# A change to a kernel

A Trainium2 kernel in Tile for eight cores. Each change is traced through the code before it is run; then its result is given, and at the end why.

## The inputs

From the reference program:

~~~python
kernel_name = 'mk_prb_d1_jaxref_r8_80b134'
~~~

The reference program's inputs, by name, type and shape, before any split over the cores:

~~~text
L0_attn_x: bfloat16 [4, 1024, 128]
L0_attn_wq: bfloat16 [128, 128]
L0_attn_bq: bfloat16 [128]
L0_attn_wk: bfloat16 [128, 128]
L0_attn_bk: bfloat16 [128]
L0_attn_wv: bfloat16 [128, 128]
L0_attn_bv: bfloat16 [128]
L0_attn_wo: bfloat16 [128, 128]
L0_attn_bo: bfloat16 [128]
L0_ffn_norm_scale: bfloat16 [128]
L0_ffn_gate_w: bfloat16 [32, 128]
L0_ffn_gate_b: bfloat16 [32]
L0_ffn_w1: bfloat16 [32, 256, 128]
L0_ffn_b1: bfloat16 [32, 256]
L0_ffn_w2: bfloat16 [32, 128, 128]
L0_ffn_b2: bfloat16 [32, 128]
~~~

## The kernel

This version passes the check below.

~~~python
import ml_dtypes
import numpy as np
from concourse import bass, mybir
F32 = mybir.dt.float32
BF = mybir.dt.bfloat16
FH = mybir.dt.float16
U16 = mybir.dt.uint16
I32 = mybir.dt.int32
ALU = mybir.AluOpType
ACT = mybir.ActivationFunctionType
AXX = mybir.AxisListType.X
NEG = -1e30
ALPHA = 1.702
SCMAX = float(7 * ALPHA / (1 + np.exp(-7 * ALPHA)))
EPS = 1e-5
R8 = ("core_a", "core_b", "hbm")
PAD = 512
NB = 63
def input_shard_spec():
    return {
        "L0_attn_x": (("core_a", "core_b"), None, None),
        "L0_ffn_w1": (R8, None, None),
        "L0_ffn_w2": (R8, None, None),
        "L0_ffn_b1": (R8, None),
    }
def constants():
    p = np.arange(128)[:, None]
    a = {}
    a["id"] = np.eye(128)
    a["cen"] = np.eye(128) - 1 / 128
    a["band"] = np.where(np.arange(130)[None, :] >= p + 2, 0, NEG)
    a["cf"] = np.where(p < 2, 1 / 128, 0) * np.ones((1, 128))
    b = {}
    b["tri"] = np.where(p < np.arange(128)[None, :], 1, 0)
    slot = lambda e: e % 4 * 8 + e // 4
    e = np.arange(32)
    on = lambda row: np.broadcast_to(row, (128, row.size))
    b["ioe"] = on(e)
    b["full"] = on(64 * (slot(e) + 1))
    b["basea"] = on(64 * slot(e))
    b["basex"] = on(64 * (31 - slot(e)))
    b["tri32"] = np.where((p < 32) & (slot(p % 32) < slot(e)[None, :]), 64, 0)
    b["perm"] = np.where((p < 32) & (slot(p % 32) == e[None, :]), 1, 0)
    b["ioc"] = on(64 * np.arange(1, 8))
    b["tok"] = np.repeat(np.arange(4) * 128 - 256 + p, 2, axis=1)
    b["iohi"] = on(128 * np.arange(32))
    b["iolo"] = on(np.arange(128))
    c = {}
    c["iotok"] = on(np.arange(512) - 256)
    c["sel"] = np.concatenate([np.where(p == q * 16 + np.arange(128)[None, :] % 16, 1, 0) for q in range(8)], axis=1)
    return a, b, c
def kernel(tc, ins, outs):
    nc = tc.nc
    V, S, G, T = nc.vector, nc.scalar, nc.gpsimd, nc.tensor
    g = lambda n: ins["L0_" + n]
    bf = ml_dtypes.bfloat16
    groups = constants()
    c_dram = [nc.inline_tensor(np.concatenate(list(k.values()), axis=1).astype(np.float32).astype(bf), f"c_{i}") for i, k in enumerate(groups)]
    rk = np.zeros((2, 3, 1024), np.float32)
    for h in range(2):
        rk[h, 0, :512] = 1
        rk[h, 1, 511] = 1
        rk[h, 0, 512:] = NEG * h
        rk[h, 1, 512] = NEG * (1 - h)
        rk[h, 2, 512:] = 1
    rk = rk[:, [2, 0, 1]]
    c_rk = nc.inline_tensor(rk.reshape(6, 1024).astype(bf), "c_rk")
    E = mybir.EngineType
    with tc.sbuf_pool(name="sb", bufs=1) as sb, tc.psum_pool(name="pw", bufs=2) as pw, tc.psum_pool(name="pm", bufs=3) as pm, tc.psum_pool(name="pa", bufs=1) as pa, tc.sbuf_pool(name="wk", bufs=3) as wk:
        t_ = lambda shape, dt, name: sb.tile(shape, dt, name=name)
        m_ = lambda shape, dt, name: pm.tile(shape, dt, name=name, tag="m")
        w_ = lambda shape, dt, name: pw.tile(shape, dt, name=name, tag="w")
        flat = lambda ap: ap.rearrange("p n f -> p (n f)")
        with tc.manual_schedule(engines={E.PE, E.Activation, E.DVE, E.Pool}):
            wup = t_([128, 512], BF, "wup")
            V.memset(wup[:], 0.0)
            warm = t_([128, 8], BF, "warm")
            wps = w_([128, 512], F32, "wps")
            for i in range(9):
                T.matmul(wps[:], lhsT=wup[:, 0:128], rhs=wup[:], start=True, stop=True)
            onesb = t_([128, 128], BF, "onesb")
            V.memset(onesb[:], 1.0)
            ones1 = onesb[0:1, :]
            bcc = t_([2, 1024], BF, "bcc")
            V.memset(bcc[:], 0.0)
            V.memset(bcc[:].rearrange("p (f t) -> p f t", t=2)[:, :, 1], 7.0)
            vt = t_([128, 8, 129], BF, "vt")
            V.memset(vt[:, :, 128:129], 1.0)
            rkt = t_([128, 1024], BF, "rkt")
            V.memset(rkt[:], 0.0)
            tT = t_([128, PAD + 512], BF, "tT")
            V.memset(tT[:, 0:PAD], 0.0)
            hh = nc.sync.partition_id() & 1
            x = g("attn_x")[0]
            xk = t_([128, 8, 128], BF, "xk")
            ct = [t_([128, sum(v.shape[1] for v in k.values())], BF, f"ct{i}") for i, k in enumerate(groups)]
            cv = {}
            for i, k in enumerate(groups):
                o = 0
                for n, v in k.items():
                    cv[n] = ct[i][:, o:o + v.shape[1]]
                    o += v.shape[1]
            wat = t_([128, 4, 128], BF, "wat")
            w1n = t_([128, 4, 2, 128], BF, "w1n")
            w2n = t_([128, 4, 128], BF, "w2n")
            ncol = t_([128, 1], BF, "ncol")
            gwn = t_([32, 128], BF, "gwn")
            bcol = t_([128, 2], BF, "bcol")
            gbb = t_([128, 32], BF, "gbb")
            bor = t_([1, 128], BF, "bor")
            b2n = t_([32, 128], BF, "b2n")
            wa = lambda i, n: (wat[:, i], g("attn_" + n)[:, :])
            nc.scalar.dma_start(out=ct[0][:], in_=c_dram[0][:, :])
            nc.scalar.dma_start(out=w1n[:], in_=g("ffn_w1").rearrange("e (p t) h -> p e t h", t=2))
            S.copy(out=warm[:], in_=wup[:, 0:8])
            nc.scalar.dma_start(out=bcc[0:1, :], in_=g("ffn_b1").rearrange("e f -> (e f)").unsqueeze(0))
            nc.scalar.dma_start(out=ct[1][:], in_=c_dram[1][:, :])
            for o, i in [(gwn[:], g("ffn_gate_w")[:, :]),
                         (ncol[:], g("ffn_norm_scale")[:].unsqueeze(1)),
                         (gbb[:], g("ffn_gate_b")[:].partition_broadcast(128)),
                         (bcol[:, 0:1], g("attn_bq")[:].unsqueeze(1)),
                         (bcol[:, 1:2], g("attn_bv")[:].unsqueeze(1))]:
                G.dma_start(out=o, in_=i)
            for o, i in [(xk[:, 0:4], x[bass.ds(hh * 512, 512), :].rearrange("(p n) d -> p n d", n=4)),
                         (w2n[:], g("ffn_w2").rearrange("e h f -> h e f")),
                         (xk[:, 4:8], x[bass.ds(512 - hh * 512, 512), :].rearrange("(p n) d -> p n d", n=4)),
                         wa(0, "wq"), wa(1, "wk"), wa(2, "wv"), wa(3, "wo"),
                         (rkt[0:3], c_rk[bass.ds(hh * 3, 3), :]),
                         (ct[2][:], c_dram[2][:, :]),
                         (bor[:], g("attn_bo")[:].unsqueeze(0)),
                         (b2n[:], g("ffn_b2")[:, :])]:
                nc.sync.dma_start(out=o, in_=i)
            idb = cv["id"]
            mhalf = t_([128, 4], F32, "mhalf")
            G.memset(mhalf[:], -0.5)
            x64 = t_([32, 1], F32, "x64")
            G.iota(x64[:], pattern=[[0, 1]], base=0, channel_multiplier=64, allow_small_or_imprecise_dtypes=True)
            U = [t_([128, 8, 192], BF, f"U{i}") for i in range(3)]
            V.memset(U[0][:], 0.0)
            acc = pa.tile([128, 4, 128], F32, name="acc")
            rt = flat(acc[:])
            st = t_([128, 8, 6], F32, "st")
            mv = t_([128, 8, 2], F32, "mv")
            ve = t_([128, 12], F32, "ve")
            rr = t_([128, 12], F32, "rr")
            nsc = t_([128, 1], F32, "nsc")
            r12 = rr[:, 4:8]
            def stats(i):
                V.bn_stats(out=st[:, i], in_=xk[:, i])
            def aggr(i):
                V.bn_aggr(out=mv[:, i], in_=st[:, i])
            def root(a):
                G.tensor_tensor(out=rr[:, a:a + 4], in0=ve[:, a:a + 4], in1=mhalf[:], op=ALU.pow)
            cenf = t_([128, 128], F32, "cenf")
            V.tensor_copy(out=cenf[:], in_=cv["cen"])
            for i in range(4):
                stats(i)
                if i:
                    aggr(i - 1)
            aggr(3)
            V.tensor_scalar(out=ve[:, 4:8], in0=mv[:, 0:4, 1], scalar1=1.0 + EPS, scalar2=EPS * EPS, op0=ALU.mult, op1=ALU.add)
            root(4)
            V.tensor_scalar(out=ve[:, 0:4], in0=mv[:, 0:4, 1], scalar1=EPS, scalar2=None, op0=ALU.add)
            root(0)
            V.tensor_copy(out=nsc[:], in_=ncol[:, 0:1])
            for i in range(4):
                T.matmul(acc[:, i], lhsT=xk[:, i], rhs=idb, start=True, stop=True)
            xT = t_([128, 512], BF, "xT")
            S.copy(out=xT[:], in_=rt)
            wt = w_([128, 8, 128], BF, "wt")
            for e in range(4):
                for k in range(2):
                    T.transpose(wt[:, e * 2 + k], w1n[:, e, k], idb)
            gtp = m_([128, 32], BF, "gtp")
            T.transpose(gtp[:], gwn[:], idb[0:32, 0:32])
            gs = t_([128, 32], F32, "gs")
            V.tensor_scalar(out=gs[:], in0=gtp[:], scalar1=nsc[:, 0:1], scalar2=None, op0=ALU.mult)
            wt2 = m_([128, 4, 128], BF, "wt2")
            for e in range(4):
                T.transpose(wt2[:, e], w2n[:, e], idb)
            T.matmul(rt[:, 0:32], lhsT=cenf[:], rhs=gs[:], start=True, stop=True)
            stats(4)
            stats(5)
            gwT = t_([128, 2, 32], BF, "gwT")
            V.tensor_copy(out=gwT[:, 0], in_=rt[:, 0:32])
            V.tensor_tensor(out=gwT[:, 1], in0=rt[:, 0:32], in1=gwT[:, 0], op=ALU.subtract)
            gbf = t_([128, 32], F32, "gbf")
            V.scalar_tensor_tensor(out=gbf[:], in0=cv["ioe"], scalar=-(2.0 ** -20), in1=gbb[:], op0=ALU.mult, op1=ALU.add)
            stats(6)
            stats(7)
            for i in range(4, 8):
                aggr(i)
            V.tensor_scalar(out=ve[:, 8:12], in0=mv[:, 4:8, 1], scalar1=EPS, scalar2=None, op0=ALU.add)
            root(8)
            ws = t_([128, 4, 2, 128], BF, "ws")
            mine = t_([128, 4, 3, 128], BF, "mine")
            W = t_([128, 4, 8, 384], BF, "W")
            for u in range(2):
                S.activation(out=ws[:, u * 2:u * 2 + 2].rearrange("p e k f -> p (e k) f"), in_=wt[:, u * 4:u * 4 + 4], func=ACT.Copy, scale=nsc[:, 0:1])
            S.copy(out=mine[:, :, 2], in_=wt2[:])
            bsv = bcc[:].rearrange("p (e f t) -> p e t f", e=4, t=2)
            cp = w_([128, 4, 2, 128], F32, "cp")
            for e in range(4):
                T.matmul(cp[:, e], lhsT=cv["cf"][0:2, :], rhs=bsv[:, e], start=(e % 2 == 0), stop=False)
            gps = acc[:, 1].rearrange("p (n e) -> p n e", n=4)
            def centre(u):
                T.matmul(cp[:, u * 2:u * 2 + 2], lhsT=cv["cen"], rhs=ws[:, u * 2:u * 2 + 2], start=False, stop=True)
                S.copy(out=mine[:, u * 2:u * 2 + 2, 0:2], in_=cp[:, u * 2:u * 2 + 2])
            centre(0)
            for i in range(4):
                for k in range(2):
                    T.matmul(gps[:, i], lhsT=xT[:, i * 128:(i + 1) * 128], rhs=gwT[:, k], start=(k == 0), stop=(k == 1))
            waT = t_([128, 3, 128], BF, "waT")
            AW = t_([128, 2, 128], BF, "AW")
            bqk = t_([128, 1], F32, "bqk")
            wap = m_([128, 3, 128], BF, "wap")
            for i in range(3):
                T.transpose(wap[:, i], wat[:, i], idb)
            centre(1)
            S.copy(out=waT[:], in_=wap[:])
            aps = m_([128, 512], F32, "aps")
            T.matmul(aps[:, 256:257], lhsT=waT[:, 1], rhs=bcol[:, 0:1], start=True, stop=True)
            T.matmul(aps[:, 0:128], lhsT=waT[:, 0], rhs=waT[:, 1], start=True, stop=True)
            T.matmul(aps[:, 128:256], lhsT=waT[:, 2], rhs=wat[:, 3], start=True, stop=True)
            S.activation(out=AW[:, 0], in_=aps[:, 0:128], func=ACT.Copy, scale=0.5 ** 0.5)
            S.activation(out=bqk[:], in_=aps[:, 256:257], func=ACT.Copy, scale=0.5 ** 0.5)
            S.copy(out=AW[:, 1], in_=aps[:, 128:256])
            with tc.collective(replica_groups=[list(range(8))], shared_outs=[W[:]], sems=4) as cc:
                for e in range(4):
                    cc.remote_dma_broadcast_einops(W[:, e], mine[:, e].rearrange("p k f -> p (k f)"), remote_sem=cc.sems[e], repeat="R p f -> S p R f")
                for e in range(4):
                    cc.wait_inc(cc.sems[e], 16, acquire=[W[:, e]])
            def spin(tile, n):
                for _ in range(n):
                    T.matmul(tile, lhsT=wup[:, 0:128], rhs=wup[:], start=True, stop=True)
            nb1 = t_([128, 8], F32, "nb1")
            xn = t_([128, 8, 128], BF, "xn")
            tb = t_([128, 4, 128], BF, "tb")
            o12 = t_([128, 4], F32, "o12")
            def shift(a):
                V.scalar_tensor_tensor(out=nb1[:, a:a + 4], in0=mv[:, a:a + 4, 0], scalar=-1.0, in1=rr[:, a * 2:a * 2 + 4], op0=ALU.mult, op1=ALU.mult)
            lg = t_([128, 4, 32], F32, "lg")
            V.tensor_tensor(out=lg[:], in0=gps, in1=r12.unsqueeze(2).to_broadcast([128, 4, 32]), op=ALU.mult)
            shift(0)
            V.tensor_tensor(out=lg[:], in0=lg[:], in1=gbf[:].unsqueeze(1).to_broadcast([128, 4, 32]), op=ALU.add)
            V.tensor_tensor(out=o12[:], in0=mv[:, 0:4, 0], in1=r12, op=ALU.mult)
            m8 = t_([128, 4, 8], F32, "m8")
            for i in range(4):
                V.max(out=m8[:, i], in_=lg[:, i])
            V.tensor_scalar(out=o12[:], in0=o12[:], scalar1=-1.0, scalar2=1.0, op0=ALU.mult, op1=ALU.add)
            for i in range(4):
                G.tensor_scalar(out=tb[:, i], in0=xk[:, i], scalar1=r12[:, i:i + 1], scalar2=o12[:, i:i + 1], op0=ALU.mult, op1=ALU.add)
            mk = t_([128, 4, 32], BF, "mk")
            V.tensor_tensor(out=mk[:], in0=lg[:], in1=m8[:, :, 3:4].to_broadcast([128, 4, 32]), op=ALU.is_ge)
            ex = t_([128, 4, 4], F32, "ex")
            V.tensor_tensor(out=ex[:], in0=m8[:, :, 0:4], in1=m8[:, :, 0:1].to_broadcast([128, 4, 4]), op=ALU.subtract)
            S.activation(out=ex[:], in_=ex[:], func=ACT.Exp)
            cnp = rt[0:32, 480:481]
            pop = acc[:, 2].rearrange("p (n e) -> p n e", n=4)
            xbp = acc[:, 0].rearrange("p (n e) -> p n e", n=4)
            for n in range(4):
                T.matmul(cnp, lhsT=mk[:, n], rhs=onesb[:, 0:1], start=(n == 0), stop=(n == 3))
            T.matmul(pop, lhsT=ones1, rhs=cv["basea"][0:1].unsqueeze(1).to_broadcast([1, 4, 32]), start=True, stop=False)
            T.matmul(pop, lhsT=cv["tri"], rhs=mk[:], start=False, stop=False)
            for k in range(3):
                T.matmul(pop[:, k + 1:4], lhsT=onesb[:], rhs=mk[:, k].unsqueeze(1).to_broadcast([128, 3 - k, 32]), start=False, stop=(k == 2))
            ei = t_([128, 4, 8], U16, "ei")
            for i in range(4):
                V.max_index(out=ei[:, i], in_max=m8[:, i], in_values=lg[:, i])
            OH = t_([128, 4, 4, 32], BF, "OH")
            shift(4)
            V.tensor_tensor(out=OH[:], in0=ei[:, :, 0:4].unsqueeze(3).to_broadcast([128, 4, 4, 32]), in1=cv["ioe"].unsqueeze(1).unsqueeze(1).to_broadcast([128, 4, 4, 32]), op=ALU.is_equal)
            cnt = t_([32, 2], F32, "cnt")
            V.tensor_copy(out=cnt[:, 0:1], in_=cnp)
            jk = t_([32, 32], F32, "jk")
            V.tensor_scalar(out=jk[:, 0:7], in0=cv["ioc"][0:32], scalar1=cnt[:, 0:1], scalar2=0.0, op0=ALU.is_lt, op1=ALU.add, accum_out=cnt[:, 1:2])
            ge = t_([128, 4, 32], F32, "ge")
            V.tensor_tensor(out=ge[:], in0=pop, in1=cv["full"].unsqueeze(1).to_broadcast([128, 4, 32]), op=ALU.is_ge)
            def norm(i):
                S.activation(out=xn[:, i], in_=xk[:, i], func=ACT.Identity, scale=rr[:, i + i // 4 * 4:i + i // 4 * 4 + 1], bias=nb1[:, i:i + 1])
            for i in range(8):
                norm(i)
            xnT = t_([128, 1024], BF, "xnT")
            xnp = m_([128, 8, 128], BF, "xnp")
            for i in range(4):
                T.transpose(xnp[:, i], xn[:, i], idb)
            S.copy(out=xnT[:, 0:512], in_=flat(xnp[:, 0:4]))
            ttp = m_([128, 4, 128], BF, "ttp")
            for i in range(4):
                T.transpose(ttp[:, i], tb[:, i], idb)
            S.copy(out=tT[:, PAD:PAD + 512], in_=flat(ttp[:]))
            tn = t_([32, 32], BF, "tn")
            V.tensor_scalar(out=tn[:], in0=cv["tri32"][0:32], scalar1=cnt[:, 1:2], scalar2=None, op0=ALU.mult)
            T.matmul(xbp, lhsT=ones1, rhs=cv["basex"][0:1].unsqueeze(1).to_broadcast([1, 4, 32]), start=True, stop=False)
            T.matmul(xbp, lhsT=onesb[0:32, :], rhs=tn[:].unsqueeze(1).to_broadcast([32, 4, 32]), start=False, stop=True)
            V.tensor_tensor(out=ge[:], in0=ge[:], in1=xbp, op=ALU.mult)
            zs = t_([128, 4], F32, "zs")
            V.reduce_sum(out=zs[:], in_=ex[:], axis=AXX)
            V.tensor_tensor(out=ge[:], in0=ge[:], in1=pop, op=ALU.add)
            rz = t_([128, 4], F32, "rz")
            V.reciprocal(out=rz[:], in_=zs[:])
            pk = t_([128, 4, 4, 32], F32, "pk")
            V.tensor_tensor(out=pk[:], in0=OH[:], in1=ge[:].unsqueeze(2).to_broadcast([128, 4, 4, 32]), op=ALU.mult)
            w2t = t_([128, 4, 4, 2], BF, "w2t")
            V.tensor_tensor(out=w2t[:], in0=ex[:].unsqueeze(3).to_broadcast([128, 4, 4, 2]), in1=rz[:].unsqueeze(2).unsqueeze(3).to_broadcast([128, 4, 4, 2]), op=ALU.mult)
            ps = t_([128, 16], F32, "ps")
            V.reduce_sum(out=ps[:], in_=pk[:].rearrange("p n k e -> p (n k) e"), axis=AXX)
            qp = m_([128, 512], F32, "qp")
            T.matmul(qp[:], lhsT=AW[:, 0], rhs=xnT[:, 0:512], start=True, stop=True)
            qT = t_([128, 512], BF, "qT")
            S.activation(out=qT[:], in_=qp[:], func=ACT.Identity, bias=bqk[:, 0:1])
            for i in range(4, 8):
                T.transpose(xnp[:, i], xn[:, i], idb)
            S.copy(out=xnT[:, 512:1024], in_=flat(xnp[:, 4:8]))
            xep = rt[0:32, 128:160]
            T.matmul(xep, lhsT=onesb[0:32, 0:32], rhs=tn[:], start=True, stop=True)
            eb = t_([32, 1], F32, "eb")
            ebb = t_([32, 1], BF, "ebb")
            lo2 = t_([128, 16, 2], BF, "lo2")
            hi2 = t_([128, 16, 2], BF, "hi2")
            pb = ps[:].unsqueeze(2).to_broadcast([128, 16, 2])
            rnd = t_([128, 16], F32, "rnd")
            V.tensor_scalar(out=rnd[:], in0=ps[:], scalar1=-63.5, scalar2=1.5 * 2.0 ** 30, op0=ALU.add, op1=ALU.add)
            V.tensor_scalar(out=jk[:], in0=xep, scalar1=x64[:], scalar2=-1.0, op0=ALU.is_le, op1=ALU.add, accum_out=eb[:])
            V.tensor_scalar(out=hi2[:], in0=rnd[:].unsqueeze(2).to_broadcast([128, 16, 2]), scalar1=-1.5 * 2.0 ** 30, scalar2=None, op0=ALU.add)
            V.tensor_copy(out=ebb[:], in_=eb[:])
            V.tensor_tensor(out=lo2[:], in0=pb, in1=hi2[:], op=ALU.subtract)
            off = lambda m, n: 0 if m - n >= 2 else (2 if m - n == -3 else 1)
            bq = lambda s: cv["band"][:, 2 - s:2 - s + 128]
            mx = t_([128, 8], F32, "mx")
            P = t_([128, 4, 1024], BF, "P")
            s0s = {}
            def score(n):
                s0 = w_([128, 1024], F32, "s0")
                ql = qT[:, n * 128:(n + 1) * 128]
                T.matmul(s0[:, 0:512], lhsT=ql, rhs=xnT[:, 0:512], start=True, stop=False)
                for m in range(4):
                    T.matmul(s0[:, m * 128:(m + 1) * 128], lhsT=idb, rhs=bq(off(m, n)), start=False, stop=(m == 3))
                T.matmul(s0[:, 512:1024], lhsT=ql, rhs=xnT[:, 512:1024], start=True, stop=False)
                T.matmul(s0[:, 512:1024], lhsT=rkt[:, n * 128:(n + 1) * 128], rhs=rkt[:, 512:1024], start=False, stop=True)
                s0s[n] = s0
            def top(n):
                V.reduce_max(out=mx[:, n:n + 1], in_=s0s[n][:], axis=AXX)
            def prob(n):
                V.tensor_scalar(out=mx[:, n + 4:n + 5], in0=mx[:, n:n + 1], scalar1=-0.125, scalar2=None, op0=ALU.mult)
                return S.activation(out=P[:, n], in_=s0s[n][:], func=ACT.Exp, scale=0.125, bias=mx[:, n + 4:n + 5])
            score(0)
            erp = rt[0:1, 160:192]
            T.matmul(erp, lhsT=ebb[:], rhs=idb[0:32, 0:32], start=True, stop=True)
            Hi = t_([128, 16, 32], BF, "Hi")
            HT = t_([128, 16, 64], BF, "HT")
            Lo = t_([128, 16, 128], BF, "Lo")
            two = lambda ap, n: ap.rearrange("p j (s t) -> p j s t", t=2)
            V.tensor_tensor(out=two(Hi[:], 16), in0=hi2[:].unsqueeze(2).to_broadcast([128, 16, 16, 2]), in1=cv["iohi"].rearrange("p (s t) -> p s t", t=2).unsqueeze(1).to_broadcast([128, 16, 16, 2]), op=ALU.is_equal)
            exm = t_([128, 4, 32], F32, "exm")
            G.tensor_tensor(out=exm[:], in0=lg[:], in1=m8[:, :, 0:1].to_broadcast([128, 4, 32]), op=ALU.subtract)
            G.tensor_tensor(out=HT[:, :, 32:64], in0=Hi[:], in1=w2t[:].rearrange("p n k t -> p (n k) t")[:, :, 0:1].to_broadcast([128, 16, 32]), op=ALU.mult)
            V.tensor_tensor(out=HT[:, :, 0:32].rearrange("p (n k) (s t) -> p n k s t", n=4, t=2), in0=Hi[:].rearrange("p (n k) (s t) -> p n k s t", n=4, t=2), in1=cv["tok"].rearrange("p (n t) -> p n t", t=2).unsqueeze(2).unsqueeze(2).to_broadcast([128, 4, 4, 16, 2]), op=ALU.mult)
            for h in range(2):
                s = slice(h * 8, h * 8 + 8)
                V.tensor_tensor(out=two(Lo[:, s], 8), in0=lo2[:, s].unsqueeze(2).to_broadcast([128, 8, 64, 2]), in1=cv["iolo"].rearrange("p (s t) -> p s t", t=2).unsqueeze(1).to_broadcast([128, 8, 64, 2]), op=ALU.is_equal)
            xo = t_([1, 32], I32, "xo")
            nop = V.tensor_scalar(out=xo[:], in0=erp, scalar1=384.0, scalar2=None, op0=ALU.mult)
            S.activation(out=exm[:], in_=exm[:], func=ACT.Exp)
            G.tensor_tensor(out=exm[:], in0=exm[:], in1=mk[:], op=ALU.mult)
            comb = t_([128, 4, 32], BF, "comb")
            G.tensor_tensor(out=comb[:], in0=exm[:], in1=rz[:].unsqueeze(2).to_broadcast([128, 4, 32]), op=ALU.mult)
            lt = m_([128, 320], F32, "lt")
            lp = lt[:, 0:64]
            ip = lt[:, 64:320].rearrange("p (q h) -> p q h", q=8)
            for j in range(16):
                T.matmul(lp, lhsT=Lo[:, j], rhs=HT[:, j], start=(j == 0), stop=(j == 15))
            tkb = t_([128, 32], BF, "tkb")
            S.copy(out=tkb[:], in_=lp[:, 0:32])
            tw = t_([128, 64], F32, "tw")
            S.copy(out=tw[:], in_=lp)
            for q in range(8):
                T.matmul(ip[:, q], lhsT=cv["sel"][:, q * 128:(q + 1) * 128], rhs=tkb[:], start=True, stop=True)
            score(1)
            idx = t_([128, 256], U16, "idx")
            S.activation(out=idx[:].rearrange("p (h q) -> p q h", q=8), in_=ip, func=ACT.Copy, bias=256.0)
            XS = t_([128, NB * 64], BF, "XS")
            o = 0
            for n in (528, 480, 1008, 1008, 1008):
                last_g = G.indirect_copy(out=XS[:, o:o + n], data=tT[:, PAD:], idxs=idx[:, o // 16:(o + n) // 16], i_know_this_is_slow=True)
                o += n
            res = t_([128, 4, 128], F32, "res")
            G.tensor_tensor(out=res[:], in0=xk[:, 0:4], in1=xn[:, 0:4], op=ALU.add)
            for i in (1, 2):
                G.memset(U[i][:], 0.0)
            evs = [t_([128, 8, 256], BF, f"every{h}") for h in range(2)]
            G.memset(evs[0][:, 0, 0:2], 0.0)
            C = t_([128, 32, 512], BF, "C")
            def spread(c):
                V.tensor_scalar(out=C[:, c], in0=cv["iotok"], scalar1=tw[:, c:c + 1], scalar2=tw[:, 32 + c:33 + c], op0=ALU.is_equal, op1=ALU.mult)
            for n in range(4):
                top(n)
                last_e = prob(n)
                if n < 2:
                    score(n + 2)
                spread(n)
        Wx = t_([128, 32, 384], BF, "Wx")
        Wf = W[:].rearrange("p e r f -> p (e r f)")
        for b in range(4):
            for k, (q, en) in enumerate([(nc.sync, E.SP), (G, E.Pool)]):
              with tc.issue_after((last_g if k else nop).ins):
                _, regs = nc.values_load_multi_w_load_instructions(xo[0:1, b * 8 + k * 4:b * 8 + k * 4 + 4], engines=[en], min_val=0, max_val=31 * 384, skip_runtime_bounds_check_because="384 times a count of at most 31 experts")
                for i, r in enumerate(regs):
                    if b * 8 + k * 4 + i < NB - 32:
                        q.dma_start(out=Wx[:, b * 8 + k * 4 + i], in_=Wf[:, bass.ds(r, 384)])
        wof = lambda j: W[:, j // 8, j % 8] if j < 32 else Wx[:, j - 32]
        pT = t_([128, 4, 8, 128], BF, "pT")
        rzo = t_([128, 4], F32, "rzo")
        held = {}
        def glu(b):
            nb = min(8, NB - b * 8)
            gl = w_([128, 2, 512], F32, "gl")
            for k in (1, 0):
                for j in range(nb):
                    T.matmul(gl[:, k, j * 64:(j + 1) * 64], lhsT=wof(b * 8 + j)[:, k * 128:(k + 1) * 128], rhs=XS[:, b * 512 + j * 64:b * 512 + (j + 1) * 64], start=True, stop=True)
            nb *= 64
            rl = wk.tile([128, 512], FH, name="rl")
            S.activation(out=rl[:, 0:nb], in_=gl[:, 1, 0:nb], func=ACT.Relu)
            sg = wk.tile([128, 512], BF, name="sg")
            with tc.issue_after(last_e.ins):
                S.activation(out=sg[:, 0:nb], in_=gl[:, 0, 0:nb], func=ACT.Silu, scale=ALPHA)
            lc = wk.tile([128, 512], BF, name="lc")
            V.tensor_scalar(out=lc[:, 0:nb], in0=rl[:, 0:nb], scalar1=14.0, scalar2=-6.0, op0=ALU.min, op1=ALU.add)
            sc = wk.tile([128, 512], BF, name="sc")
            V.tensor_scalar(out=sc[:, 0:nb], in0=sg[:, 0:nb], scalar1=SCMAX, scalar2=1.0 / ALPHA, op0=ALU.min, op1=ALU.mult)
            V.tensor_tensor(out=U[b % 3][:, 0:nb // 64, 64:128], in0=sc[:, 0:nb].rearrange("p (j s) -> p j s", s=64), in1=lc[:, 0:nb].rearrange("p (j s) -> p j s", s=64), op=ALU.mult)
        def down(b):
            yp = m_([128, 4, 128], F32, "yp")
            for i in range(4):
                for q in range(2):
                    j = b * 8 + i * 2 + q
                    if j < NB:
                        T.matmul(yp[:, i], lhsT=U[b % 3][:, i * 2 + q, 64 - 64 * q:192 - 64 * q], rhs=wof(j)[:, 256:384], start=(q == 0), stop=(q == 1 or j == NB - 1))
            Y = wk.tile([128, 4, 128], BF, name="Y")
            S.copy(out=Y[:], in_=yp[:])
            held[b] = Y
        def back(b):
            Y = held.pop(b)
            for i in range(4):
                for n in range(4):
                    T.matmul(acc[:, n], lhsT=C[:, b * 4 + i, n * 128:(n + 1) * 128], rhs=Y[:, i], start=False, stop=(b == 7 and i == 3 and n == 3))
        def turn(n):
            pp = m_([128, 8, 128], BF, "pp")
            for m in range(8):
                T.transpose(pp[:, m], P[:, n, m * 128:(m + 1) * 128], idb)
            S.copy(out=pT[:, n], in_=pp[:])
        def values(j):
            vp = m_([128, 4, 128], F32, "vp")
            for i in range(4):
                T.matmul(vp[:, i], lhsT=xnT[:, (j * 4 + i) * 128:(j * 4 + i + 1) * 128], rhs=AW[:, 1], start=True, stop=True)
            S.copy(out=vt[:, j * 4:j * 4 + 4, 0:128], in_=vp[:])
        def attn_out(n):
            op = m_([128, 129], F32, "op")
            for m in range(8):
                T.matmul(op[:], lhsT=pT[:, n, m], rhs=vt[:, m], start=(m == 0), stop=(m == 7))
            V.reciprocal(out=rzo[:, n:n + 1], in_=op[:, 128:129])
            V.scalar_tensor_tensor(out=res[:, n], in0=op[:, 0:128], scalar=rzo[:, n:n + 1], in1=res[:, n], op0=ALU.mult, op1=ALU.add)
        values(0)
        values(1)
        ctp = m_([32, 512], BF, "ctp")
        for i in range(4):
            T.transpose(ctp[:, i * 128:(i + 1) * 128], comb[:, i], idb)
        cT = t_([32, 512], BF, "cT")
        S.copy(out=cT[:], in_=ctp[:])
        brp = m_([1, 128], F32, "brp")
        T.matmul(brp[:], lhsT=bcol[:, 1:2], rhs=wat[:, 3], start=True, stop=False)
        T.matmul(brp[:], lhsT=ones1[:, 0:1], rhs=bor[:], start=False, stop=True)
        brw = t_([1, 128], BF, "brw")
        S.copy(out=brw[:], in_=brp[:])
        T.matmul(acc[:], lhsT=ones1, rhs=brw[:].unsqueeze(1).to_broadcast([1, 4, 128]), start=True, stop=False)
        for n in range(4):
            T.matmul(acc[:, n], lhsT=cT[:, n * 128:(n + 1) * 128], rhs=b2n[:], start=False, stop=False)
        for b in range(10):
            if b < 8:
                glu(b)
                for c in range(4 + b * 4, min(32, 8 + b * 4)):
                    spread(c)
            if 1 <= b <= 8:
                down(b - 1)
            if b >= 2:
                back(b - 2)
            if b <= 3:
                turn(b)
            elif b <= 7:
                attn_out(b - 4)
        outv = outs[0].rearrange("b s d -> (b s d)").rearrange("(r p h f) -> h p r f", r=8, p=128, h=2)
        obs = []
        for h in range(2):
            ob = t_([128, 256], BF, f"ob{h}")
            V.tensor_tensor(out=ob[:], in0=flat(acc[:, h * 2:h * 2 + 2]), in1=flat(res[:, h * 2:h * 2 + 2]), op=ALU.add)
            obs.append(ob)
        behind = tc.issue_after(last_g.ins)
        behind.__enter__()
        if True:
            shipping = tc.collective(replica_groups=[list(range(8))], shared_outs=[evs[0][:], evs[1][:]], sems=2)
            cc = shipping.__enter__()
        if True:
            for h in range(2):
                cc.remote_dma_broadcast_einops(evs[h][:], obs[h][:], remote_sem=cc.sems[h], repeat="R p f -> S p R f")
            behind.__exit__(None, None, None)
            for h in range(2):
                cc.wait_inc(cc.sems[h], 16, acquire=[evs[h][:]])
        shipping.__exit__(None, None, None)
        for h in range(2):
            nc.sync.dma_start(out=outv[h], in_=evs[h][:])
~~~

## The check

Each version is built for the chip and then run in the instruction-level simulator with its race detector on. The run must end, and the outputs must be finite and agree with the reference within bounds. A version can fail by a data race, a semaphore race, a deadlock, NaN or inf, wrong values, a read of memory that it has not written, or a refusal by the build. The simulator fills memory that was never written with NaN and refuses most reads of bytes that still belong to an earlier tile. Tile gives a tile its slot at its first write; tiles of one tag take their slots in the order in which the code first writes them, while other ready work may be reordered; a deadlock over slots is found when the kernel is built.

## Change 1, to the kernel above

~~~diff
--- before.py
+++ after.py
@@ -9,7 +9,8 @@
 ALU = mybir.AluOpType
 ACT = mybir.ActivationFunctionType
 AXX = mybir.AxisListType.X
-NEG = -1e30
+BIG = 1e30
+QK = -(128 ** -0.5)
 ALPHA = 1.702
 SCMAX = float(7 * ALPHA / (1 + np.exp(-7 * ALPHA)))
 EPS = 1e-5
@@ -28,7 +29,7 @@
     a = {}
     a["id"] = np.eye(128)
     a["cen"] = np.eye(128) - 1 / 128
-    a["band"] = np.where(np.arange(130)[None, :] >= p + 2, 0, NEG)
+    a["band"] = np.where(np.arange(130)[None, :] >= p + 2, 0, BIG)
     a["cf"] = np.where(p < 2, 1 / 128, 0) * np.ones((1, 128))
     b = {}
     b["tri"] = np.where(p < np.arange(128)[None, :], 1, 0)
@@ -60,8 +61,8 @@
     for h in range(2):
         rk[h, 0, :512] = 1
         rk[h, 1, 511] = 1
-        rk[h, 0, 512:] = NEG * h
-        rk[h, 1, 512] = NEG * (1 - h)
+        rk[h, 0, 512:] = BIG * h
+        rk[h, 1, 512] = BIG * (1 - h)
         rk[h, 2, 512:] = 1
     rk = rk[:, [2, 0, 1]]
     c_rk = nc.inline_tensor(rk.reshape(6, 1024).astype(bf), "c_rk")
@@ -135,8 +136,9 @@
             G.memset(mhalf[:], -0.5)
             x64 = t_([32, 1], F32, "x64")
             G.iota(x64[:], pattern=[[0, 1]], base=0, channel_multiplier=64, allow_small_or_imprecise_dtypes=True)
-            U = [t_([128, 8, 192], BF, f"U{i}") for i in range(3)]
-            V.memset(U[0][:], 0.0)
+            U = [t_([128, 4, 3, 64], BF, f"U{i}") for i in range(3)]
+            for i in range(3):
+                G.memset(U[i][:, :, 1], 0.0)
             acc = pa.tile([128, 4, 128], F32, name="acc")
             rt = flat(acc[:])
             st = t_([128, 8, 6], F32, "st")
@@ -222,8 +224,8 @@
             T.matmul(aps[:, 256:257], lhsT=waT[:, 1], rhs=bcol[:, 0:1], start=True, stop=True)
             T.matmul(aps[:, 0:128], lhsT=waT[:, 0], rhs=waT[:, 1], start=True, stop=True)
             T.matmul(aps[:, 128:256], lhsT=waT[:, 2], rhs=wat[:, 3], start=True, stop=True)
-            S.activation(out=AW[:, 0], in_=aps[:, 0:128], func=ACT.Copy, scale=0.5 ** 0.5)
-            S.activation(out=bqk[:], in_=aps[:, 256:257], func=ACT.Copy, scale=0.5 ** 0.5)
+            S.activation(out=AW[:, 0], in_=aps[:, 0:128], func=ACT.Copy, scale=QK)
+            S.activation(out=bqk[:], in_=aps[:, 256:257], func=ACT.Copy, scale=QK)
             S.copy(out=AW[:, 1], in_=aps[:, 128:256])
             with tc.collective(replica_groups=[list(range(8))], shared_outs=[W[:]], sems=4) as cc:
                 for e in range(4):
@@ -276,10 +278,19 @@
             V.tensor_scalar(out=jk[:, 0:7], in0=cv["ioc"][0:32], scalar1=cnt[:, 0:1], scalar2=0.0, op0=ALU.is_lt, op1=ALU.add, accum_out=cnt[:, 1:2])
             ge = t_([128, 4, 32], F32, "ge")
             V.tensor_tensor(out=ge[:], in0=pop, in1=cv["full"].unsqueeze(1).to_broadcast([128, 4, 32]), op=ALU.is_ge)
-            def norm(i):
-                S.activation(out=xn[:, i], in_=xk[:, i], func=ACT.Identity, scale=rr[:, i + i // 4 * 4:i + i // 4 * 4 + 1], bias=nb1[:, i:i + 1])
-            for i in range(8):
-                norm(i)
+            tn = t_([32, 32], BF, "tn")
+            V.tensor_scalar(out=tn[:], in0=cv["tri32"][0:32], scalar1=cnt[:, 1:2], scalar2=None, op0=ALU.mult)
+            s0s = {n: w_([128, 1024], F32, "s0") for n in range(2)}
+            spin(s0s[0][:, 0:512], 1)
+            T.matmul(xbp, lhsT=ones1, rhs=cv["basex"][0:1].unsqueeze(1).to_broadcast([1, 4, 32]), start=True, stop=False)
+            T.matmul(xbp, lhsT=onesb[0:32, :], rhs=tn[:].unsqueeze(1).to_broadcast([32, 4, 32]), start=False, stop=True)
+            xep = rt[0:32, 128:160]
+            T.matmul(xep, lhsT=onesb[0:32, 0:32], rhs=tn[:], start=True, stop=True)
+            for i in range(4):
+                S.activation(out=xn[:, i], in_=xk[:, i], func=ACT.Identity, scale=rr[:, i:i + 1], bias=nb1[:, i:i + 1])
+            for i in range(4, 8):
+                G.tensor_scalar(out=xn[:, i], in0=xk[:, i], scalar1=rr[:, i + 4:i + 5], scalar2=nb1[:, i:i + 1], op0=ALU.mult, op1=ALU.add)
+            spin(s0s[0][:, 0:512], 1)
             xnT = t_([128, 1024], BF, "xnT")
             xnp = m_([128, 8, 128], BF, "xnp")
             for i in range(4):
@@ -289,10 +300,6 @@
             for i in range(4):
                 T.transpose(ttp[:, i], tb[:, i], idb)
             S.copy(out=tT[:, PAD:PAD + 512], in_=flat(ttp[:]))
-            tn = t_([32, 32], BF, "tn")
-            V.tensor_scalar(out=tn[:], in0=cv["tri32"][0:32], scalar1=cnt[:, 1:2], scalar2=None, op0=ALU.mult)
-            T.matmul(xbp, lhsT=ones1, rhs=cv["basex"][0:1].unsqueeze(1).to_broadcast([1, 4, 32]), start=True, stop=False)
-            T.matmul(xbp, lhsT=onesb[0:32, :], rhs=tn[:].unsqueeze(1).to_broadcast([32, 4, 32]), start=False, stop=True)
             V.tensor_tensor(out=ge[:], in0=ge[:], in1=xbp, op=ALU.mult)
             zs = t_([128, 4], F32, "zs")
             V.reduce_sum(out=zs[:], in_=ex[:], axis=AXX)
@@ -309,62 +316,62 @@
             T.matmul(qp[:], lhsT=AW[:, 0], rhs=xnT[:, 0:512], start=True, stop=True)
             qT = t_([128, 512], BF, "qT")
             S.activation(out=qT[:], in_=qp[:], func=ACT.Identity, bias=bqk[:, 0:1])
+            spin(s0s[0][:, 0:512], 1)
             for i in range(4, 8):
                 T.transpose(xnp[:, i], xn[:, i], idb)
             S.copy(out=xnT[:, 512:1024], in_=flat(xnp[:, 4:8]))
-            xep = rt[0:32, 128:160]
-            T.matmul(xep, lhsT=onesb[0:32, 0:32], rhs=tn[:], start=True, stop=True)
-            eb = t_([32, 1], F32, "eb")
-            ebb = t_([32, 1], BF, "ebb")
             lo2 = t_([128, 16, 2], BF, "lo2")
             hi2 = t_([128, 16, 2], BF, "hi2")
             pb = ps[:].unsqueeze(2).to_broadcast([128, 16, 2])
             rnd = t_([128, 16], F32, "rnd")
             V.tensor_scalar(out=rnd[:], in0=ps[:], scalar1=-63.5, scalar2=1.5 * 2.0 ** 30, op0=ALU.add, op1=ALU.add)
-            V.tensor_scalar(out=jk[:], in0=xep, scalar1=x64[:], scalar2=-1.0, op0=ALU.is_le, op1=ALU.add, accum_out=eb[:])
             V.tensor_scalar(out=hi2[:], in0=rnd[:].unsqueeze(2).to_broadcast([128, 16, 2]), scalar1=-1.5 * 2.0 ** 30, scalar2=None, op0=ALU.add)
-            V.tensor_copy(out=ebb[:], in_=eb[:])
             V.tensor_tensor(out=lo2[:], in0=pb, in1=hi2[:], op=ALU.subtract)
-            off = lambda m, n: 0 if m - n >= 2 else (2 if m - n == -3 else 1)
-            bq = lambda s: cv["band"][:, 2 - s:2 - s + 128]
-            mx = t_([128, 8], F32, "mx")
-            P = t_([128, 4, 1024], BF, "P")
-            s0s = {}
-            def score(n):
-                s0 = w_([128, 1024], F32, "s0")
-                ql = qT[:, n * 128:(n + 1) * 128]
-                T.matmul(s0[:, 0:512], lhsT=ql, rhs=xnT[:, 0:512], start=True, stop=False)
-                for m in range(4):
-                    T.matmul(s0[:, m * 128:(m + 1) * 128], lhsT=idb, rhs=bq(off(m, n)), start=False, stop=(m == 3))
-                T.matmul(s0[:, 512:1024], lhsT=ql, rhs=xnT[:, 512:1024], start=True, stop=False)
-                T.matmul(s0[:, 512:1024], lhsT=rkt[:, n * 128:(n + 1) * 128], rhs=rkt[:, 512:1024], start=False, stop=True)
-                s0s[n] = s0
-            def top(n):
-                V.reduce_max(out=mx[:, n:n + 1], in_=s0s[n][:], axis=AXX)
-            def prob(n):
-                V.tensor_scalar(out=mx[:, n + 4:n + 5], in0=mx[:, n:n + 1], scalar1=-0.125, scalar2=None, op0=ALU.mult)
-                return S.activation(out=P[:, n], in_=s0s[n][:], func=ACT.Exp, scale=0.125, bias=mx[:, n + 4:n + 5])
-            score(0)
-            erp = rt[0:1, 160:192]
-            T.matmul(erp, lhsT=ebb[:], rhs=idb[0:32, 0:32], start=True, stop=True)
             Hi = t_([128, 16, 32], BF, "Hi")
             HT = t_([128, 16, 64], BF, "HT")
             Lo = t_([128, 16, 128], BF, "Lo")
             two = lambda ap, n: ap.rearrange("p j (s t) -> p j s t", t=2)
             V.tensor_tensor(out=two(Hi[:], 16), in0=hi2[:].unsqueeze(2).to_broadcast([128, 16, 16, 2]), in1=cv["iohi"].rearrange("p (s t) -> p s t", t=2).unsqueeze(1).to_broadcast([128, 16, 16, 2]), op=ALU.is_equal)
-            exm = t_([128, 4, 32], F32, "exm")
-            G.tensor_tensor(out=exm[:], in0=lg[:], in1=m8[:, :, 0:1].to_broadcast([128, 4, 32]), op=ALU.subtract)
             G.tensor_tensor(out=HT[:, :, 32:64], in0=Hi[:], in1=w2t[:].rearrange("p n k t -> p (n k) t")[:, :, 0:1].to_broadcast([128, 16, 32]), op=ALU.mult)
             V.tensor_tensor(out=HT[:, :, 0:32].rearrange("p (n k) (s t) -> p n k s t", n=4, t=2), in0=Hi[:].rearrange("p (n k) (s t) -> p n k s t", n=4, t=2), in1=cv["tok"].rearrange("p (n t) -> p n t", t=2).unsqueeze(2).unsqueeze(2).to_broadcast([128, 4, 4, 16, 2]), op=ALU.mult)
             for h in range(2):
                 s = slice(h * 8, h * 8 + 8)
                 V.tensor_tensor(out=two(Lo[:, s], 8), in0=lo2[:, s].unsqueeze(2).to_broadcast([128, 8, 64, 2]), in1=cv["iolo"].rearrange("p (s t) -> p s t", t=2).unsqueeze(1).to_broadcast([128, 8, 64, 2]), op=ALU.is_equal)
-            xo = t_([1, 32], I32, "xo")
-            nop = V.tensor_scalar(out=xo[:], in0=erp, scalar1=384.0, scalar2=None, op0=ALU.mult)
+            eb = t_([32, 1], F32, "eb")
+            V.tensor_scalar(out=jk[:], in0=xep, scalar1=x64[:], scalar2=-1.0, op0=ALU.is_le, op1=ALU.add, accum_out=eb[:])
+            ebb = t_([32, 1], BF, "ebb")
+            V.tensor_copy(out=ebb[:], in_=eb[:])
+            exm = t_([128, 4, 32], F32, "exm")
+            G.tensor_tensor(out=exm[:], in0=lg[:], in1=m8[:, :, 0:1].to_broadcast([128, 4, 32]), op=ALU.subtract)
             S.activation(out=exm[:], in_=exm[:], func=ACT.Exp)
             G.tensor_tensor(out=exm[:], in0=exm[:], in1=mk[:], op=ALU.mult)
             comb = t_([128, 4, 32], BF, "comb")
             G.tensor_tensor(out=comb[:], in0=exm[:], in1=rz[:].unsqueeze(2).to_broadcast([128, 4, 32]), op=ALU.mult)
+            off = lambda m, n: 0 if m - n >= 2 else (2 if m - n == -3 else 1)
+            bq = lambda s: cv["band"][:, 2 - s:2 - s + 128]
+            mx = t_([128, 4], F32, "mx")
+            P = t_([128, 4, 1024], BF, "P")
+            def score(n):
+                s0 = s0s.get(n) or w_([128, 1024], F32, "s0")
+                ql = qT[:, n * 128:(n + 1) * 128]
+                T.matmul(s0[:, 0:512], lhsT=ql, rhs=xnT[:, 0:512], start=True, stop=False)
+                for m in range(4):
+                    T.matmul(s0[:, m * 128:(m + 1) * 128], lhsT=idb, rhs=bq(off(m, n)), start=False, stop=(m == 3))
+                T.matmul(s0[:, 512:1024], lhsT=rkt[:, n * 128:(n + 1) * 128], rhs=rkt[:, 512:1024], start=True, stop=False)
+                T.matmul(s0[:, 512:1024], lhsT=ql, rhs=xnT[:, 512:1024], start=False, stop=True)
+                s0s[n] = s0
+            def top(n):
+                return V.tensor_reduce(out=mx[:, n:n + 1], in_=s0s[n][:], axis=AXX, op=ALU.min)
+            def prob(n):
+                return S.activation(out=P[:, n], in_=s0s[n][:], func=ACT.Exp, scale=-1.0, bias=mx[:, n:n + 1])
+            def values(j):
+                vp = m_([128, 4, 128], F32, "vp")
+                for i in range(4):
+                    T.matmul(vp[:, i], lhsT=xnT[:, (j * 4 + i) * 128:(j * 4 + i + 1) * 128], rhs=AW[:, 1], start=True, stop=True)
+                S.copy(out=vt[:, j * 4:j * 4 + 4, 0:128], in_=vp[:])
+            score(0)
+            values(0)
+            values(1)
             lt = m_([128, 320], F32, "lt")
             lp = lt[:, 0:64]
             ip = lt[:, 64:320].rearrange("p (q h) -> p q h", q=8)
@@ -374,9 +381,13 @@
             S.copy(out=tkb[:], in_=lp[:, 0:32])
             tw = t_([128, 64], F32, "tw")
             S.copy(out=tw[:], in_=lp)
+            erp = rt[0:1, 160:192]
+            T.matmul(erp, lhsT=ebb[:], rhs=idb[0:32, 0:32], start=True, stop=True)
             for q in range(8):
                 T.matmul(ip[:, q], lhsT=cv["sel"][:, q * 128:(q + 1) * 128], rhs=tkb[:], start=True, stop=True)
             score(1)
+            xo = t_([1, 32], I32, "xo")
+            nop = V.tensor_scalar(out=xo[:], in0=erp, scalar1=384.0, scalar2=None, op0=ALU.mult)
             idx = t_([128, 256], U16, "idx")
             S.activation(out=idx[:].rearrange("p (h q) -> p q h", q=8), in_=ip, func=ACT.Copy, bias=256.0)
             XS = t_([128, NB * 64], BF, "XS")
@@ -386,18 +397,30 @@
                 o += n
             res = t_([128, 4, 128], F32, "res")
             G.tensor_tensor(out=res[:], in0=xk[:, 0:4], in1=xn[:, 0:4], op=ALU.add)
-            for i in (1, 2):
-                G.memset(U[i][:], 0.0)
             evs = [t_([128, 8, 256], BF, f"every{h}") for h in range(2)]
             G.memset(evs[0][:, 0, 0:2], 0.0)
             C = t_([128, 32, 512], BF, "C")
             def spread(c):
                 V.tensor_scalar(out=C[:, c], in0=cv["iotok"], scalar1=tw[:, c:c + 1], scalar2=tw[:, 32 + c:33 + c], op0=ALU.is_equal, op1=ALU.mult)
             for n in range(4):
-                top(n)
+                last_t = top(n)
                 last_e = prob(n)
                 if n < 2:
                     score(n + 2)
+            ctp = m_([32, 512], BF, "ctp")
+            for i in range(4):
+                T.transpose(ctp[:, i * 128:(i + 1) * 128], comb[:, i], idb)
+            cT = t_([32, 512], BF, "cT")
+            S.copy(out=cT[:], in_=ctp[:])
+            brp = m_([1, 128], F32, "brp")
+            T.matmul(brp[:], lhsT=bcol[:, 1:2], rhs=wat[:, 3], start=True, stop=False)
+            T.matmul(brp[:], lhsT=ones1[:, 0:1], rhs=bor[:], start=False, stop=True)
+            brw = t_([1, 128], BF, "brw")
+            S.copy(out=brw[:], in_=brp[:])
+            T.matmul(acc[:], lhsT=ones1, rhs=brw[:].unsqueeze(1).to_broadcast([1, 4, 128]), start=True, stop=False)
+            for n in range(4):
+                T.matmul(acc[:, n], lhsT=cT[:, n * 128:(n + 1) * 128], rhs=b2n[:], start=False, stop=False)
+            for n in range(4):
                 spread(n)
         Wx = t_([128, 32, 384], BF, "Wx")
         Wf = W[:].rearrange("p e r f -> p (e r f)")
@@ -428,14 +451,16 @@
             V.tensor_scalar(out=lc[:, 0:nb], in0=rl[:, 0:nb], scalar1=14.0, scalar2=-6.0, op0=ALU.min, op1=ALU.add)
             sc = wk.tile([128, 512], BF, name="sc")
             V.tensor_scalar(out=sc[:, 0:nb], in0=sg[:, 0:nb], scalar1=SCMAX, scalar2=1.0 / ALPHA, op0=ALU.min, op1=ALU.mult)
-            V.tensor_tensor(out=U[b % 3][:, 0:nb // 64, 64:128], in0=sc[:, 0:nb].rearrange("p (j s) -> p j s", s=64), in1=lc[:, 0:nb].rearrange("p (j s) -> p j s", s=64), op=ALU.mult)
+            pairs = lambda ap, a, n, q: ap[:, a * 128:a * 128 + n * q * 64].rearrange("p (j q s) -> p j q s", q=q, s=64)
+            for a, n, q in [(0, nb // 128, 2)] + [(nb // 128, 1, 1)] * (nb // 64 % 2):
+                V.tensor_tensor(out=U[b % 3][:, a:a + n, 0:2 * q - 1:2], in0=pairs(sc, a, n, q), in1=pairs(lc, a, n, q), op=ALU.mult)
         def down(b):
             yp = m_([128, 4, 128], F32, "yp")
             for i in range(4):
                 for q in range(2):
                     j = b * 8 + i * 2 + q
                     if j < NB:
-                        T.matmul(yp[:, i], lhsT=U[b % 3][:, i * 2 + q, 64 - 64 * q:192 - 64 * q], rhs=wof(j)[:, 256:384], start=(q == 0), stop=(q == 1 or j == NB - 1))
+                        T.matmul(yp[:, i], lhsT=U[b % 3][:, i, q:q + 2].rearrange("p a s -> p (a s)"), rhs=wof(j)[:, 256:384], start=(q == 0), stop=(q == 1 or j == NB - 1))
             Y = wk.tile([128, 4, 128], BF, name="Y")
             S.copy(out=Y[:], in_=yp[:])
             held[b] = Y
@@ -449,37 +474,18 @@
             for m in range(8):
                 T.transpose(pp[:, m], P[:, n, m * 128:(m + 1) * 128], idb)
             S.copy(out=pT[:, n], in_=pp[:])
-        def values(j):
-            vp = m_([128, 4, 128], F32, "vp")
-            for i in range(4):
-                T.matmul(vp[:, i], lhsT=xnT[:, (j * 4 + i) * 128:(j * 4 + i + 1) * 128], rhs=AW[:, 1], start=True, stop=True)
-            S.copy(out=vt[:, j * 4:j * 4 + 4, 0:128], in_=vp[:])
         def attn_out(n):
             op = m_([128, 129], F32, "op")
             for m in range(8):
                 T.matmul(op[:], lhsT=pT[:, n, m], rhs=vt[:, m], start=(m == 0), stop=(m == 7))
             V.reciprocal(out=rzo[:, n:n + 1], in_=op[:, 128:129])
             V.scalar_tensor_tensor(out=res[:, n], in0=op[:, 0:128], scalar=rzo[:, n:n + 1], in1=res[:, n], op0=ALU.mult, op1=ALU.add)
-        values(0)
-        values(1)
-        ctp = m_([32, 512], BF, "ctp")
-        for i in range(4):
-            T.transpose(ctp[:, i * 128:(i + 1) * 128], comb[:, i], idb)
-        cT = t_([32, 512], BF, "cT")
-        S.copy(out=cT[:], in_=ctp[:])
-        brp = m_([1, 128], F32, "brp")
-        T.matmul(brp[:], lhsT=bcol[:, 1:2], rhs=wat[:, 3], start=True, stop=False)
-        T.matmul(brp[:], lhsT=ones1[:, 0:1], rhs=bor[:], start=False, stop=True)
-        brw = t_([1, 128], BF, "brw")
-        S.copy(out=brw[:], in_=brp[:])
-        T.matmul(acc[:], lhsT=ones1, rhs=brw[:].unsqueeze(1).to_broadcast([1, 4, 128]), start=True, stop=False)
-        for n in range(4):
-            T.matmul(acc[:, n], lhsT=cT[:, n * 128:(n + 1) * 128], rhs=b2n[:], start=False, stop=False)
         for b in range(10):
             if b < 8:
                 glu(b)
                 for c in range(4 + b * 4, min(32, 8 + b * 4)):
-                    spread(c)
+                    with tc.issue_after(last_t.ins):
+                        spread(c)
             if 1 <= b <= 8:
                 down(b - 1)
             if b >= 2:
~~~

### Trace

1. The diff, hunk by hunk:
 - `NEG` becomes `BIG` (positive), with new `QK`. Band and `rk` masks change sign.
 - `U` becomes three `[128,4,3,64]` tiles; only block 1 is zeroed, by `G`.
 - `AW[:,0]` and `bqk` are scaled by `QK`.
 - `tn`, `xbp` and `xep` move up. Two `s0` tiles are created early (tag "w") and `spin` writes `s0s[0]`. `xn` 4..7 moves to `G`.
 - `eb`, `ebb`, `exm`, `comb`, `erp` and `xo` move. `score`, `top` and `prob` are rewritten for a minimum. `values` runs earlier (tag "m").
 - `ctp`, `brp` and the `acc` start move inside the manual block.
 - `glu` and `down` use the new `U` layout. Later `spread` calls follow `last_t`.

2. Is the negated softmax equal to the old one? Before: factor 0.5**0.5 = 0.7071 in `AW`, then 0.125, product 0.08839. Now `QK` = -0.08839, and `scale=-1.0`. `AW[:,0]` and `bqk` both carry it, so `qT` is negated as a whole, bias included. `P = exp(-s + min s)`, whose exponent is at most 0. The maximum of the old logits is the minimum of the new ones. The two agree.

3. Do the masks survive the sign change? A masked key holds s + bf16(1e30), which fp32 absorbs to the same constant. For h=1, query 1023 has every key masked: the band covers 0..511 and `rk[1,0,512:] = BIG` covers the rest, so all s equal one constant, the fused multiply-add gives 0, and the row is uniform as before. For h=0, query 511 meets `rk[0,1,512] = BIG`, masking column 512. Zeros times 1e30 give 0, and no inf arises. A partly masked row has exp(-1e30) = 0.

4. The second half of `score` now issues the `rkt` matmul with `start=True` and `ql` with `start=False`. Columns 512:1024 are the second bank of the two-bank tile, so the first half's bits in the other bank are untouched. The Trainium skill's PSUM page says the first matmul of a group clears its bank and later ones add; the same 512 columns are covered by both. The sum is the same.

5. Tag "w" has 2 slots of 2 banks. First writes: `wps`, `wt`, `cp`, `s0[0]` (first `spin`), `s0[1]` (`score(1)`), then `score(2)`, `score(3)`, `gl`. Does `s0[0]` wait on something later in the program? It takes a slot whose readers are the `ws` activations on `wt` or earlier, all written well before. `s0[1]` follows `cp`, read in `centre(1)`, also earlier. `score(2)` follows `prob(0)`, and `score(3)` follows `prob(1)`. No cycle. `s0s.get(n) or w_(...)` returns the made tile for 0 and 1 under ordinary object truth; for 2 and 3 the get is None. Each `spin` writes zeros that the `start=True` in `score(0)` overwrites.

6. Tag "m" has 3 slots of one bank. Order from `xnp` on: `xnp`, `ttp`, `qp`, `vp`, `vp`, `lt`, `ctp`, `brp`, then the loop. The first `vp` needs a slot among `xnp`, `ttp` and `qp`; their last readers (`xnT[:,512:]`, `tT`, `qT`) precede `values(0)`. `lt` needs the third of these. `ctp` and `brp` reuse `vp` slots read by the `vt` copies. With banks 4+3+1 = 8, PSUM still fits.

7. The `acc` bank: `gps` 128:256, `pop` 256:384, `xbp` 0:128, `cnp` 480, `xep` 128:160, `erp` 160:192. Does `xep` destroy `gps`? `lg` read `gps` before `max`, written earlier, and the same tile is tracked. Do the early starts hurt `pop`? Its group ended with k=2 (`stop=True`), and clearing touches bits, not data, by the same PSUM page; `ge + pop` later still reads the values. `xbp` ends before `xep` starts. `jk` reads `xep` before `erp` and `acc[:]` are written.

8. The moved `acc[:]` matmul has `start=True` over the whole bank. Is any group or unread value left? `xo` reads `erp` before it in program order, and the bank dependency holds it. After it come `b2n` matmuls and `back`, all `start=False`; no later matmul with `start=True` targets `acc`. The accumulation survives. `comb`, `bor`, `wat[:,3]` and `bcol` all have writers ahead.

9. `xn` on `G` for i=4: `rr[:, 8:9]`, `nb1[:, 4:5]`; for i=7: `rr[:, 11:12]`. The old index i+4 gives the same columns. `shift(4)` and `root(8)` write them earlier. All operands are SBUF, so the rule that GpSimd cannot touch PSUM is met. The transposes of `xn` 4..7 wait on `G` by tile dependency.

10. `U` writes. b=0: nb=512, list is `(0,4,2)`; the slice `0:3:2` gives blocks 0 and 2, shape [128,4,2,64]; `pairs` gives 0:512 as [128,4,2,64]. Element j=2i+q goes to block 2q of pair i. b=4 is the same on `U[1]`. b=7: nb=448, `(0,3,2)` then `(3,1,1)`: slice `0:1:2` is block 0, source columns 384:448, shape [128,1,1,64]. All shapes match.

11. `U` reads. q=0 takes blocks 0,1 = [data, zero]; q=1 takes 1,2 = [zero, data]; each is 128 contiguous columns. The old windows 64:192 and 0:128 gave the same. At b=7, i=3, q=1 is j=63, skipped by `j < NB`, so stale block 2 is not read. Could block 1 be unwritten? `G.memset(U[i][:, :, 1], 0.0)` covers i=0..2, and block 1 is never overwritten.

12. Smaller places. `mx` is now [128,4], and only n=0..3 are used. `tensor_reduce` with min along X on PSUM is a VectorE read. `last_t` is its instruction; later `spread` calls are on the same engine and come after it, so that edge points backwards only. `nop` still exists before the register loads. `exm`, `comb` and `ebb` are each written before use. `res` still reads `xn[:,0:4]`. SBUF use falls: each `U` goes from 3072 to 1536 bytes.

13. Weighing: no fault was found. The riskiest new access is the single-zero-block `U` read at the ragged tail, closed by `if j < NB` and the `(3,1,1)` write. Next is the whole-bank start on `acc`, closed by its place after the `xo` read and by the absence of later starts. What remains is builder acceptance of the stepped slice and the tile truth test, which no printed line contradicts. The forecast is a pass.

Verdict before the run: it passes the check (chance of passing: 86 in 100).

### Result

The version passed the check.

## Why change 1 passed

A near version read memory that it had not written, or went out of bounds:

~~~text
concourse.bass_interp.WorkerFailure: Worker process crashed during simulation: 1 (exit code 1), 2 (exit code 1), 3 (exit code 1), 4 (exit code 1), 5 (exit code 1), 6 (exit code 1), 7 (exit code 1), 8 (exit code 1)
Worker 1 raised RuntimeError: Attempt to read data for sbuf tensor sc_1094 (id: 131) accessed memory that's potentially conflicting with
- sc_892 (line 440, id: 116)
(The other workers' errors are in this exception's `raised`, and on stderr.)
~~~

From that version to this one (the hunks that bear on the fault; 9 others are left out):

~~~diff
--- before.py
+++ after.py
@@ -440,5 +452,7 @@
             sc = wk.tile([128, 512], BF, name="sc")
             V.tensor_scalar(out=sc[:, 0:nb], in0=sg[:, 0:nb], scalar1=SCMAX, scalar2=1.0 / ALPHA, op0=ALU.min, op1=ALU.mult)
-            V.tensor_tensor(out=U[b % 3][:, :, 0::2], in0=sc[:].rearrange("p (j q s) -> p j q s", q=2, s=64), in1=lc[:].rearrange("p (j q s) -> p j q s", q=2, s=64), op=ALU.mult)
+            pairs = lambda ap, a, n, q: ap[:, a * 128:a * 128 + n * q * 64].rearrange("p (j q s) -> p j q s", q=q, s=64)
+            for a, n, q in [(0, nb // 128, 2)] + [(nb // 128, 1, 1)] * (nb // 64 % 2):
+                V.tensor_tensor(out=U[b % 3][:, a:a + n, 0:2 * q - 1:2], in0=pairs(sc, a, n, q), in1=pairs(lc, a, n, q), op=ALU.mult)
         def down(b):
             yp = m_([128, 4, 128], F32, "yp")
~~~

The easiest place to break was the product into `U` on the last trip of `glu`. With `NB = 63`, b=7 has `nb = min(8, 63 - 56) = 7`, then 448 columns. `lc` and `sc` are `[128, 512]` tiles of a pool with `bufs=3`, written only through `0:nb`, so columns 448:512 of this trip's tiles are unwritten and their slots last served an earlier trip.

This version reads through `pairs`: b=7 gives `(0, 3, 2)` for columns 0:384 and `(3, 1, 1)` for 384:448, so every column read was written. `down` then skips j=63 by `if j < NB`, so block 2 of the last pair is not needed.

The near version read `sc[:].rearrange(...)` and `lc[:].rearrange(...)`, all 512 columns. Its message names `sc_1094` against `sc_892`, two tiles of one tag: likely b=7 and b=4, which share a slot of three. `lc` had the same overread, but the message does not name it.

The deciding rule comes from the check and the message: most reads of bytes still belonging to an earlier tile are refused, this `tensor_tensor` read of `sc` among them. The kernel before the change bounded the same product with `0:nb`. That the overread product would land only in the block `down` skips follows from the code; its effect on a chip is not run.

The trace in hindsight. Step 10 decided it: "nb=448", `(0,3,2)` and `(3,1,1)`, with "source columns 384:448", recounts correctly and shows that the sources end at 448. It matched shapes, though, and did not ask who wrote columns 448:512 of `sc` and `lc`. Step 13 put the risk in the "single-zero-block `U` read", whereas the near version failed on the source read. The result settles its two open doubts: the build accepts the stepped slice `0:2 * q - 1:2`, and `s0s.get(n) or w_(...)` works with a tile. The mask, PSUM slot and `acc` counts in steps 3 and 5 to 8 also recount correctly. No step rested on left-out lines.

To carry over. When an elementwise operation over rotating tiles is reshaped, recompute the ragged last trip for every source as well as the destination, and check that no source read goes past the columns written in that trip, even if the extra result is never used.
